# Gated cross-attention with quantised feed-forward: completion semaphore for packing the attention output, kept per batch parity

A Trainium2 kernel in raw Bass, reviewed for correctness before it was run.

## The reference

~~~python
import numpy as np
import jax
import jax.numpy as jnp
def _softmax(x, axis=-1):
    return jax.nn.softmax(x, axis=axis)
def _gelu(x):
    return jax.nn.gelu(x, approximate=True)
def _silu(x):
    return jax.nn.silu(x)
def _sigmoid(x):
    return jax.nn.sigmoid(x)
def _layernorm(x, axis=-1, eps=1e-05):
    m = jnp.mean(x, axis=axis, keepdims=True)
    v = jnp.var(x, axis=axis, keepdims=True)
    return (x - m) / jnp.sqrt(v + eps)
def _scatter_add(tgt, idx, src, axis=0):
    return tgt.at[idx].add(src)
def _segment_sum(src, seg, n):
    return jax.ops.segment_sum(src, seg, n)
kernel_name = 'mk_flamingo_gated_d1_seqx_r4_4a680b'
def setup_inputs(seed: int=0):
    np.random.seed(seed)
    _w = jnp.asarray
    def _rec_inputs():
        import jax
        import jax.numpy as jnp
        _rk = jax.random.key(seed)
        x = 7.22e-05 + 1 * jax.random.normal(jax.random.fold_in(_rk, 1), (16, 256, 256), jnp.float32)
        _lenS = 256 - jax.random.randint(jax.random.fold_in(_rk, 7), (16,), 0, max(1, 256 // 4) + 1, jnp.int32)
        _lenS2 = 256 - jax.random.randint(jax.random.fold_in(_rk, 8), (16,), 0, max(1, 256 // 4) + 1, jnp.int32)
        _ctx_1024P = jax.random.normal(jax.random.fold_in(_rk, 11), (16, 16, 256), jnp.float32)
        _ctx_1024c = jax.random.dirichlet(jax.random.fold_in(_rk, 511), 0.3 * jnp.ones((16,), jnp.float32), (16, 256))
        _ctx_1024t = jnp.einsum('bsk,bkd->bsd', _ctx_1024c, _ctx_1024P)
        _ctx_1024t = _ctx_1024t * jax.lax.rsqrt(jnp.mean(jnp.square(_ctx_1024t)) + 1e-12) * 0.953939
        ctx_1024 = 4.13588e-05 + 0.999923 * (_ctx_1024t + 0.3 * jax.random.normal(jax.random.fold_in(_rk, 611), (16, 256, 256), jnp.float32))
        _g = jax.random.normal(jax.random.fold_in(_rk, 9001), (2, 1), jnp.float32)
        _g = jnp.sign(_g) * jnp.maximum(jnp.abs(_g), 1.0) + (_g == 0) * 1.0
        g_xattn = _g[0]
        g_ffn = _g[1]
        return (x, ctx_1024, g_xattn, g_ffn)
    x, ctx_1024, g_xattn, g_ffn = _rec_inputs()
    def _L0_xattn_setup():
        import jax, jax.numpy as jnp
        import numpy as np
        EMBED_DIM = 256
        NUM_HEADS = 16
        HEAD_DIM = EMBED_DIM // NUM_HEADS
        key = jax.random.key(seed)
        ks = jax.random.split(key, 11)
        B, S, D = (4, 512, EMBED_DIM)
        scale = 1.0 / np.sqrt(D)
        inp = {'Q': jax.random.normal(ks[0], (B, S, D), jnp.float32), 'K': jax.random.normal(ks[1], (B, S, D), jnp.float32), 'V': jax.random.normal(ks[2], (B, S, D), jnp.float32), 'Wq': jax.random.normal(ks[3], (D, D), jnp.float32) * scale, 'bq': jax.random.normal(ks[4], (D,), jnp.float32) * 0.01, 'Wk': jax.random.normal(ks[5], (D, D), jnp.float32) * scale, 'bk': jax.random.normal(ks[6], (D,), jnp.float32) * 0.01, 'Wv': jax.random.normal(ks[7], (D, D), jnp.float32) * scale, 'bv': jax.random.normal(ks[8], (D,), jnp.float32) * 0.01, 'Wo': jax.random.normal(ks[9], (D, D), jnp.float32) * scale, 'bo': jax.random.normal(ks[10], (D,), jnp.float32) * 0.01}
        return inp
    _L0_xattn_all = _L0_xattn_setup()
    _L0_xattn_in = {k: v for k, v in _L0_xattn_all.items() if k in ('Wq', 'bq', 'Wk', 'bk', 'Wv', 'bv', 'Wo', 'bo')}
    del _L0_xattn_all
    def _L0_ffn_setup():
        import jax, jax.numpy as jnp
        import numpy as np
        BLOCK = 32
        W_BITS = 4
        ACT_BITS = 16
        def act_qdq(x):
            qmax = 2.0 ** (ACT_BITS - 1) - 1.0
            scale = jnp.maximum(jnp.max(jnp.abs(x)) / qmax, 1e-12)
            return jnp.clip(jnp.round(x / scale), -qmax - 1.0, qmax) * scale
        def fixed_qdq_u16(x):
            scale = 1.0 / 65536.0
            return jnp.clip(jnp.round(x / scale), 0.0, 65535.0) * scale
        def lpbq_dequant(w):
            O, I = w.shape
            qmax = 2.0 ** (W_BITS - 1) - 1.0
            wb = w.reshape(O, I // BLOCK, BLOCK)
            s = jnp.maximum(jnp.max(jnp.abs(wb), axis=-1, keepdims=True) / qmax, 1e-12)
            wq = jnp.clip(jnp.round(wb / s), -qmax - 1.0, qmax) * s
            return wq.reshape(O, I)
        key = jax.random.key(seed)
        k1, k2, k3, k4 = jax.random.split(key, 4)
        B, S, H, I = (2, 1024, 256, 768)
        x = jax.random.normal(k1, (B, S, H), jnp.float32)
        w_gate = jax.random.normal(k2, (I, H), jnp.float32) * 0.02
        w_up = jax.random.normal(k3, (I, H), jnp.float32) * 0.02
        w_down = jax.random.normal(k4, (H, I), jnp.float32) * 0.02
        return {'x': x, 'w_gate': w_gate, 'w_up': w_up, 'w_down': w_down}
    _L0_ffn_all = _L0_ffn_setup()
    _L0_ffn_in = {k: v for k, v in _L0_ffn_all.items() if k in ('w_gate', 'w_up', 'w_down')}
    del _L0_ffn_all
    return {'x': x, 'ctx_1024': ctx_1024, 'g_xattn': g_xattn, 'g_ffn': g_ffn, 'L0_xattn_Wq': _L0_xattn_in['Wq'], 'L0_xattn_bq': _L0_xattn_in['bq'], 'L0_xattn_Wk': _L0_xattn_in['Wk'], 'L0_xattn_bk': _L0_xattn_in['bk'], 'L0_xattn_Wv': _L0_xattn_in['Wv'], 'L0_xattn_bv': _L0_xattn_in['bv'], 'L0_xattn_Wo': _L0_xattn_in['Wo'], 'L0_xattn_bo': _L0_xattn_in['bo'], 'L0_ffn_w_gate': _L0_ffn_in['w_gate'], 'L0_ffn_w_up': _L0_ffn_in['w_up'], 'L0_ffn_w_down': _L0_ffn_in['w_down']}
def reference(x, ctx_1024, g_xattn, g_ffn, L0_xattn_Wq, L0_xattn_bq, L0_xattn_Wk, L0_xattn_bk, L0_xattn_Wv, L0_xattn_bv, L0_xattn_Wo, L0_xattn_bo, L0_ffn_w_gate, L0_ffn_w_up, L0_ffn_w_down):
    import jax
    import jax.numpy as jnp
    def _L0_xattn_ref(Q, K, V, Wq, bq, Wk, bk, Wv, bv, Wo, bo):
        import jax, jax.numpy as jnp
        import numpy as np
        EMBED_DIM = 256
        NUM_HEADS = 16
        HEAD_DIM = EMBED_DIM // NUM_HEADS
        B, S, D = Q.shape
        H, Hd = (NUM_HEADS, HEAD_DIM)
        q = Q @ Wq.T + bq
        k = K @ Wk.T + bk
        v = V @ Wv.T + bv
        q = q.reshape(B, S, H, Hd).transpose(0, 2, 1, 3)
        k = k.reshape(B, S, H, Hd).transpose(0, 2, 1, 3)
        v = v.reshape(B, S, H, Hd).transpose(0, 2, 1, 3)
        scores = jnp.einsum('bhqd,bhkd->bhqk', q, k) / jnp.sqrt(jnp.float32(Hd))
        attn = jax.nn.softmax(scores, axis=-1)
        out = jnp.einsum('bhqk,bhkd->bhqd', attn, v)
        out = out.transpose(0, 2, 1, 3).reshape(B, S, D)
        return out @ Wo.T + bo
    def _L0_ffn_ref(x, w_gate, w_up, w_down):
        import jax, jax.numpy as jnp
        import numpy as np
        BLOCK = 32
        W_BITS = 4
        ACT_BITS = 16
        def act_qdq(x):
            qmax = 2.0 ** (ACT_BITS - 1) - 1.0
            scale = jnp.maximum(jnp.max(jnp.abs(x)) / qmax, 1e-12)
            return jnp.clip(jnp.round(x / scale), -qmax - 1.0, qmax) * scale
        def fixed_qdq_u16(x):
            scale = 1.0 / 65536.0
            return jnp.clip(jnp.round(x / scale), 0.0, 65535.0) * scale
        def lpbq_dequant(w):
            O, I = w.shape
            qmax = 2.0 ** (W_BITS - 1) - 1.0
            wb = w.reshape(O, I // BLOCK, BLOCK)
            s = jnp.maximum(jnp.max(jnp.abs(wb), axis=-1, keepdims=True) / qmax, 1e-12)
            wq = jnp.clip(jnp.round(wb / s), -qmax - 1.0, qmax) * s
            return wq.reshape(O, I)
        x = act_qdq(x)
        up = act_qdq(x @ lpbq_dequant(w_up).T)
        gate = act_qdq(x @ lpbq_dequant(w_gate).T)
        sig = fixed_qdq_u16(jax.nn.sigmoid(gate))
        gate = act_qdq(gate * sig)
        o = act_qdq(gate * up)
        return o @ lpbq_dequant(w_down).T
    x = x + jnp.tanh(g_xattn[0]) * _L0_xattn_ref(_layernorm(x, axis=-1), ctx_1024, ctx_1024, L0_xattn_Wq, L0_xattn_bq, L0_xattn_Wk, L0_xattn_bk, L0_xattn_Wv, L0_xattn_bv, L0_xattn_Wo, L0_xattn_bo)
    x = x + jnp.tanh(g_ffn[0]) * _L0_ffn_ref(_layernorm(x, axis=-1), L0_ffn_w_gate, L0_ffn_w_up, L0_ffn_w_down)
    return x
_drawn_inputs = setup_inputs
def setup_inputs(seed=0):
    import zlib
    import numpy as np
    out = dict(_drawn_inputs(seed))
    spreads = {}
    factors = {'L0_xattn_bq': 35.621, 'L0_xattn_bk': 64.0, 'L0_xattn_bv': 8.0, 'L0_xattn_bo': 7.816}
    for name, (base, spread) in spreads.items():
        noise = np.random.default_rng([zlib.crc32(name.encode()), seed]).standard_normal(out[name].shape)
        drawn = base * np.exp(spread * noise) if base else spread * noise
        out[name] = jnp.asarray(drawn.astype(out[name].dtype))
    for name, factor in factors.items():
        out[name] = (out[name] * factor).astype(out[name].dtype)
    return out
~~~

## The kernel before

This version failed with a semaphore race:

~~~text
SemaphoreRace: SP (I-191) increments semaphore 174:packed from 64 to 80 and is not ordered after Pool (I-6374)'s wait for it >= 64, which can be met by SP (I-154) (incremented it to 16), SP (I-155) (incremented it to 32), SP (I-156) (incremented it to 48), SP (I-157) (incremented it to 64) and also by SP (I-155) (incremented it to 32), SP (I-156) (incremented it to 48), SP (I-157) (incremented it to 64) and this update: on hardware the wait may pass after either.
~~~

Parts that the change does not touch are left out, as marked.

~~~python
from contextlib import ExitStack
import concourse.bass as bass
from concourse import mybir
ALU = mybir.AluOpType
ACT = mybir.ActivationFunctionType
AX = mybir.AxisListType
F32 = mybir.dt.float32
F16 = mybir.dt.float16
I16 = mybir.dt.int16
I32 = mybir.dt.int32
U16 = mybir.dt.uint16
RMAX = bass.bass_isa.ReduceOp.absmax
P = 128
EPS = 1e-5
WS = 16.0
FS = 256.0
MS = 64.0
HD = 16
NH = 16
PAIRS = NH // 2
QMAX = 32767.0
BLOCK = 32
LEVELS = 65536.0
def attention(nc, t, x, ctx, out):
    NB, S, D = x.shape
    KT = S // P
    UNITS = PAIRS * KT
    STEPS = range(-44, PAIRS * NB + 34)
    QA = 4
    TURN, Q, K, V, TOP0, TOP1, PROJ = -22, -19, -17, -15, -4, 0, 27
    PREP = (-15, PAIRS * (NB - 1), PAIRS * (NB - 1) + 5)
# ... lines 32 to 34 left out
    rec_dram = nc.dram_tensor("rec_dram", (2, 4, 4 * S), F32, kind="Internal").ap()
    with ExitStack() as es:
        def sb(name, shape, dt):
            return es.enter_context(nc.sbuf_tensor(name, shape, dt))
        def pb(name, shape, dt):
            return es.enter_context(nc.psum_tensor(name, shape, dt))
        def sem(name):
            return es.enter_context(nc.semaphore(name))
# ... lines 43 to 65 left out
        mv = sb("mv", [P, KT, 2], F32)
        ve = sb("ve", [P, KT], F32)
        rstd = sb("rstd", [P, KT], F32)
        xh = sb("xh", [P, 2, S], F16)
        xl = sb("xl", [P, 2, S], F16)
        ch = sb("ch", [P, 2, S], F16)
        cl = sb("cl", [P, 2, S], F16)
        qk = sb("qk", [P, 4, 2, S], F16)
        kst = sb("kst", [97, 3, PAIRS, S], F16)
        qst = sb("qst", [97, 3, 2, PAIRS, S], F16)
        vt = sb("vt", [P, 3, KT, NH, 32], F32)
        negm = sb("negm", [P, 2, KT, NH], F32)
        mrow = sb("mrow", [8, 2, S], F16)
        pt = sb("pt", [P, 2, 2, KT, 2, S], F32)
        ot = sb("ot", [P, 2, 2, 2, S], F32)
        den = sb("den", [P, 32], F32)
        rec = sb("rec", [P, 32], F32)
        recb = sb("recb", [P, 2, S], F32)
        at = sb("at", [P, 2, 2, S], F32)
        ah = sb("ah", [P, 2, S], F16)
        al = sb("al", [P, 2, S], F16)
        xr = sb("xr", [P, 2, KT, D], F32)
        xb = sb("xb", [P, KT, D], F32)
        y = sb("y", [P, KT, D], F32)
        stats2 = sb("stats2", [P, KT, 6], F32)
        mv2 = sb("mv2", [P, KT, 2], F32)
        ve2 = sb("ve2", [P, KT], F32)
        rstd2 = sb("rstd2", [P, KT], F32)
        lmaxs = sb("lmaxs", [P, NB], F32)
        lmax = sb("lmax", [P, 1], F32)
        F = t["w_gate"].shape[0]
        NW = F * D // P
        NBLK = NW // BLOCK
        wstage = sb("wstage", [P, NW], F32)
        wn = (wstage[:], wfall[:].rearrange("p n t d -> p (n t d)"), wstage[:])
        wi = sb("wi", [P, NW], I16)
        bm = sb("bm", [P, NBLK], F32)
        bs = sb("bs", [P, NBLK], F32)
        bi = sb("bi", [P, NBLK], F32)
        bf = sb("bf", [P, NBLK], F32)
        wq = sb("wq", [P, 2, 2, NW], F16)
        s_ps = [pb(f"s_ps{i}", [P, 2, S], F32) for i in range(2)]
        st_ps = [pb(f"st_ps{i}", [P, 2, S], F32) for i in range(3)]
        pv_ps = pb("pv_ps", [P, 2, S], F32)
        misc = [pb(f"misc{i}", [P, 2, S], F32) for i in range(2)]
        ident_set = sem("ident_set")
        vt_set = sem("vt_set")
        ones_set = sem("ones_set")
        qst_zeroed = sem("qst_zeroed")
        half_set = sem("half_set")
        w_loaded = sem("w_loaded")
        b_loaded = sem("b_loaded")
        bo_loaded = sem("bo_loaded")
        g_loaded = sem("g_loaded")
        wo_loaded = sem("wo_loaded")
        weights_high = sem("weights_high")
        weights_low = sem("weights_low")
        wo_high = sem("wo_high")
        wo_low = sem("wo_low")
        bias_scaled = sem("bias_scaled")
        gate_done = sem("gate_done")
        gate_scaled = sem("gate_scaled")
        bv_spread = sem("bv_spread")
        bvo_done = sem("bvo_done")
        ident16_set = sem("ident16_set")
        wn_loaded = [sem(f"wn_loaded{i}") for i in range(3)]
        blk_max = sem("blk_max")
        blk_scaled = sem("blk_scaled")
        blk_inv = sem("blk_inv")
        w_int = sem("w_int")
        w_clipped = sem("w_clipped")
        w_real = sem("w_real")
        w_high = sem("w_high")
        w_low = sem("w_low")
        w_turned = sem("w_turned")
        w_kept = sem("w_kept")
        x_loaded = [sem(f"x_loaded{i}") for i in range(3)]
        c_loaded = [sem(f"c_loaded{i}") for i in range(2)]
        stats_done = sem("stats_done")
        mv_done = sem("mv_done")
        ve_done = sem("ve_done")
        rstd_done = sem("rstd_done")
        xn_ready = sem("xn_ready")
        xt_done = sem("xt_done")
        xh_done = sem("xh_done")
        xl_done = sem("xl_done")
        ch_done = sem("ch_done")
        cl_done = sem("cl_done")
        q_done = sem("q_done")
        qh_done = sem("qh_done")
        ql_done = sem("ql_done")
        k_done = sem("k_done")
        kh_done = sem("kh_done")
        kl_done = sem("kl_done")
        v_done = sem("v_done")
        v_taken = sem("v_taken")
        stack_loaded = [sem(f"stack_loaded{i}") for i in range(2)]
        s_done = sem("s_done")
        max_done = sem("max_done")
        top_turned = [sem(f"top_turned{i}") for i in range(2)]
        top_done = [sem(f"top_done{i}") for i in range(2)]
        top_loaded = [sem(f"top_loaded{i}") for i in range(2)]
        st_done = sem("st_done")
        exp_done = sem("exp_done")
        pv_done = sem("pv_done")
        ot_taken = sem("ot_taken")
        den_loaded = sem("den_loaded")
        rec_done = sem("rec_done")
        rec_written = sem("rec_written")
        rec_loaded = sem("rec_loaded")
        packed = sem("packed")
        at_done = sem("at_done")
        ah_done = sem("ah_done")
        al_done = sem("al_done")
        xr_loaded = [sem(f"xr_loaded{i}") for i in range(2)]
        xb_done = sem("xb_done")
        o_done = sem("o_done")
        y_done = sem("y_done")
        y_stored = sem("y_stored")
        stats2_done = sem("stats2_done")
        mv2_done = sem("mv2_done")
        ve2_done = sem("ve2_done")
        rstd2_done = sem("rstd2_done")
        ln_done = sem("ln_done")
        lnmax_done = sem("lnmax_done")
        lmax_done = sem("lmax_done")
        all_done = sem("all_done")
        def late(b):
            return -6 if b >= NB - 2 else 0
        def batch(g, off):
            b, rest = divmod(g - off, PAIRS)
            return b if rest == 0 and 0 <= b < NB else None
        def ending(g, off):
            for b in range(NB):
                if g == PAIRS * b + off + late(b):
                    return b
        def before(g, off):
            return min(max(-(-(g - off) // PAIRS), 0), NB)
        def bank(g):
            return misc[(7 * (g // PAIRS) + (0, 1, 2, 3, 4, 5, 5, 6)[g % PAIRS]) % 2]
        block = es.enter_context(nc.Block())
        @block.sync
        def _(sp):
            def load_x(b):
                if b >= 3:
                    sp.wait_ge(xn_ready, b - 2)
                sp.dma_start(xt[:, b % 3], xv[b]).then_inc(x_loaded[b % 3], 16)
            def load_c(b):
                if b >= 2:
                    sp.wait_ge(cl_done, b - 1)
                    sp.wait_ge(ch_done, b - 1)
                sp.dma_start(ct[:, b % 2], cv[b]).then_inc(c_loaded[b % 2], 16)
            def load_weights(i):
                name, cols = (("w_gate", D), ("w_up", D), ("w_down", F))[i]
                sp.dma_start(wn[i].rearrange("p (f d) -> p f d", d=cols),
                             t[name].rearrange("(f p) d -> p f d", p=P)).then_inc(wn_loaded[i], 16)
            def stack_q(b):
                n = b % 3
                sp.wait_ge(ql_done, b + 1)
                if b >= 3:
                    sp.wait_ge(st_done, UNITS * (b - 2))
                sp.wait_ge(qst_zeroed, min(b + 1, 3))
                for r in range(2):
                    for d, i in enumerate((0, 0, 1)):
                        lo = 32 * d + r
                        sp.dma_start(qst[lo:lo + 31:2, n, r].rearrange("p j q -> p (j q)"),
                                     qk[r:P:2, i].rearrange("p h q -> p (h q)")).then_inc(stack_loaded[b % 2], 16)
            def stack_k(b):
                n = b % 3
                sp.wait_ge(kl_done, b + 1)
                for d, i in enumerate((2, 3, 2)):
                    sp.dma_start(kst[32 * d:32 * d + 32, n].rearrange("p j q -> p (j q)"),
                                 qk[:, i].rearrange("p h q -> p (h q)")).then_inc(stack_loaded[b % 2], 16)
            def load_tops(b, hf):
                sp.wait_ge(top_done[hf], b + 1)
                for r in range(2):
                    sp.dma_start(qst[96:97, b % 3, r, QA * hf:QA * hf + QA, :], mrow[QA * r:QA * r + QA, hf, :]
                                 ).then_inc(top_loaded[hf], 16)
            load_x(0)
            for n in "qkv":
                sp.dma_start(wf[n], t["w" + n].rearrange("(t p) e -> p t e", p=P)).then_inc(w_loaded, 16)
            load_c(0)
            load_x(1)
            sp.dma_start(bqk[:, 0, :], t["bq"]).then_inc(b_loaded, 16)
            sp.dma_start(bqk[:, 1, :], t["bk"]).then_inc(b_loaded, 16)
            load_c(1)
            load_weights(0)
            sp.dma_start(gx[:], t["gx"].rearrange("(o d) -> o d", o=1).broadcast_to((P, 1))).then_inc(g_loaded, 16)
            sp.dma_start(gf[:], t["gf"].rearrange("(o d) -> o d", o=1).broadcast_to((P, 1))).then_inc(g_loaded, 16)
            sp.dma_start(bo[:], t["bo"].rearrange("(o d) -> o d", o=1).broadcast_to((P, D))).then_inc(bo_loaded, 16)
            sp.dma_start(wof[:], t["wo"]).then_inc(wo_loaded, 16)
            sp.dma_start(bvc[:], t["bv"]).then_inc(wo_loaded, 16)
            for g in STEPS:
                if (b := batch(g, -32)) is not None and b >= 2:
                    load_c(b)
                if (b := batch(g, -15)) is not None:
                    stack_k(b)
                if (b := batch(g, 1)) is not None:
                    load_tops(b, 1)
                if (b := batch(g, 10)) is not None:
                    sp.wait_ge(ot_taken, 2 * b + 2)
                    if b:
                        sp.wait_ge(rec_done, b)
                    sp.dma_start(den[:], ot[HD:P:32, b % 2].rearrange("p v u q -> p (v u q)")).then_inc(den_loaded, 16)
                if (b := batch(g, 11)) is not None:
                    sp.wait_ge(rec_done, b + 1)
                    sp.dma_start(rec_dram[b % 2].rearrange("c (g w) -> (c g) w", w=32), rec[:]).then_inc(rec_written, 16)
                    sp.wait_ge(den_loaded, 16 * (b + 1))
                    if b >= 2:
                        sp.wait_ge(at_done, b - 1)
                    for c in range(4):
                        sp.dma_start(ot[32 * c + HD:32 * c + 32, b % 2, 0], ot[32 * c:32 * c + HD, b % 2, 1]
                                     ).then_inc(packed, 16)
                if (b := batch(g, 12)) is not None:
                    sp.wait_ge(rec_written, 16 * (b + 1))
                    sp.dma_start(recb[:].rearrange("p u q -> p (u q)"),
                                 rec_dram[b % 2].rearrange("c (v o w) -> (c v) o w", v=2, o=1).broadcast_to((8, HD, 2 * S))
                                 ).then_inc(rec_loaded, 16)
                    if b >= 2:
                        sp.wait_ge(xb_done, b - 1)
                    sp.dma_start(xr[:, b % 2], xv[b]).then_inc(xr_loaded[b % 2], 16)
                if (b := batch(g, -44)) is not None and b >= 2:
                    load_x(b)
                if (b := ending(g, 28)) is not None:
                    sp.wait_ge(y_done, b + 1)
                    sp.dma_start(ov[b], y[:]).then_inc(y_stored, 16)
                if (b := batch(g, -3)) is not None:
                    load_tops(b, 0)
                if (b := batch(g, -17)) is not None:
                    stack_q(b)
                if g == PREP[1] - 20:
                    sp.wait_ge(weights_low, 3)
                    load_weights(1)
                if g == PREP[2] - 20:
                    sp.wait_ge(w_low, 1)
                    load_weights(2)
            sp.wait_ge(y_stored, 16 * NB)
        @block.tensor
        def _(pe):
            def split_product(o, lh, ll, rh, rl):
                terms = [(l, r, k) for l, r in ((lh, rh), (lh, rl), (ll, rh)) for k in range(2)]
                for n, (l, r, k) in enumerate(terms):
                    mm = nc.tensor.matmul(o, l(k), r(k), start=n == 0, stop=n == len(terms) - 1)
                return mm
            def project(to, nm, xh_, xl_, done):
                for e in range(2):
                    mm = split_product(to[:, e, :], lambda k: wh[nm][:, k, e * P:(e + 1) * P],
                                       lambda k: wl[nm][:, k, e * P:(e + 1) * P],
                                       lambda k: xh_[:, k, :], lambda k: xl_[:, k, :])
                mm.then_inc(done, 1)
            def turn_tops(b, hf, to):
                for tt in range(KT):
                    mm = nc.tensor.transpose(to[0:8, 0, tt * P:(tt + 1) * P],
                                             negm[:, b % 2, tt, 8 * hf:8 * hf + 8], ident[:])
                mm.then_inc(top_turned[hf], 1)
            def turn_weights(i, k):
                part, half_ = k // 2, k % 2
                pe.wait_ge(w_high, i + 1)
                pe.wait_ge(w_low, i + 1)
                if 4 * i + k >= 2:
                    pe.wait_ge(w_kept, 4 * i + k - 1)
                to = (s_ps if i else st_ps)[k % 2][:].rearrange("p a b -> p (a b)").bitcast(F16)
                for f in range(6):
                    if i < 2:
                        at0 = f * D + half_ * P
                    else:
                        at0 = f % 2 * F + (3 * half_ + f // 2) * P
                    mm = nc.tensor.transpose(to[:, f * P:(f + 1) * P], wq[:, i % 2, part, at0:at0 + P], t["ident16"][:])
                mm.then_inc(w_turned, 1)
            def values(b, u):
                pe.wait_ge(exp_done, UNITS * b + 2 * KT * (u + 1))
                if u % 2 == 0:
                    pe.wait_ge(ot_taken, 2 * b + u // 2)
                if u == 0:
                    pe.wait_ge(v_taken, b + 1)
                for kt in range(KT):
                    for c in range(4):
                        mm = nc.tensor.matmul(pv_ps[32 * c:32 * c + 32, u % 2, :],
                                              vt[:, b % 3, kt, 8 * (c // 2) + 2 * u + c % 2, :],
                                              pt[:, u % 2, c // 2, kt, c % 2, :],
                                              start=kt == 0, stop=kt == KT - 1)
                mm.then_inc(pv_done, 1)
            pe.wait_ge(ident_set, 2)
            for g in STEPS:
                it, j = divmod(g, PAIRS)
                if 0 <= it + 1 < NB:
                    b = it + 1
                    if j == 0:
                        pe.wait_ge(stack_loaded[b % 2], 144 * (b // 2 + 1))
                    for tt in range(KT):
                        u = UNITS * b + KT * j + tt
                        if u >= 2:
                            pe.wait_ge(max_done, u - 1)
                        for r in range(2):
                            mm = nc.tensor.matmul(s_ps[tt][:, r, :], qst[0:96, b % 3, r, j, tt * P:(tt + 1) * P],
                                                  kst[0:96, b % 3, j, :], start=True, stop=True)
                        mm.then_inc(s_done, 1)
                if 0 <= it < NB:
                    b = it
                    if g == 0:
                        pe.wait_ge(ones_set, 1)
                        pe.wait_ge(w_kept, 4)
                    if j == 0:
                        pe.wait_ge(top_loaded[0], 32 * (b + 1))
                    if j == QA:
                        pe.wait_ge(top_loaded[1], 32 * (b + 1))
                    for kt in range(KT):
                        u = UNITS * b + KT * j + kt
                        if u >= 3:
                            pe.wait_ge(exp_done, u - 2)
                        nc.tensor.matmul(st_ps[u % 3][:], kst[:, b % 3, j, kt * P:(kt + 1) * P],
                                         qst[:, b % 3, :, j, :], start=True, stop=True).then_inc(st_done, 1)
                if (b := batch(g, V)) is not None:
                    pe.wait_ge(kl_done, before(g, K))
                    pe.wait_ge(v_taken, b)
                    pe.wait_ge(cl_done, b + 1)
                    pe.wait_ge(weights_low, 3)
                    to = bank(g)
                    for tt in range(KT):
                        mm = split_product(to[:, tt, :], lambda k: ch[:, k, tt * P:(tt + 1) * P],
                                           lambda k: cl[:, k, tt * P:(tt + 1) * P],
                                           lambda k: wh["v"][:, k, :], lambda k: wl["v"][:, k, :])
                    mm.then_inc(v_done, 1)
# ... lines 389 to 624 left out
                    nc.vector.tensor_tensor(xl[:], bank(PAIRS * b + TURN)[:], xh[:], ALU.subtract).then_inc(xl_done, 1)
                if (b := ending(g, 28)) is not None:
                    dve.wait_ge(o_done, b + 1)
                    dve.wait_ge(xb_done, b + 1)
                    if b:
                        dve.wait_ge(y_stored, 16 * b)
                        dve.wait_ge(ln_done, KT * b)
                    frm = bank(PAIRS * b + PROJ + late(b))
                    nc.vector.scalar_tensor_tensor(out=y[:], in0=frm[:], scalar=tgs[:, 0:1], in1=xb[:],
                                                   op0=ALU.mult, op1=ALU.add).then_inc(y_done, 1)
                if (b := ending(g, 29)) is not None:
                    dve.wait_ge(y_done, b + 1)
                    for tt in range(KT):
                        nc.vector.bn_stats(stats2[:, tt, :], y[:, tt, :]).then_inc(stats2_done, 1)
                    dve.wait_ge(stats2_done, KT * (b + 1))
                    for tt in range(KT):
                        nc.vector.bn_aggr(mv2[:, tt, :], stats2[:, tt, :]).then_inc(mv2_done, 1)
                if (b := ending(g, 30)) is not None and b >= NB - 2:
                    dve.wait_ge(rstd2_done, b + 1)
                    for tt in range(KT):
                        nc.vector.tensor_scalar(t["lnall"][:, b, tt * D:(tt + 1) * D], y[:, tt, :], mv2[:, tt, 0:1],
                                                rstd2[:, tt:tt + 1], ALU.subtract, ALU.mult).then_inc(ln_done, 1)
                if (b := ending(g, 34)) is not None:
                    dve.wait_ge(ln_done, KT * (b + 1))
                    nc.vector.tensor_reduce(lmaxs[:, b:b + 1], t["lnall"][:, b, :], AX.X, ALU.max,
                                            apply_absolute_value=True).then_inc(lnmax_done, 1)
                if (b := batch(g, -18)) is not None:
                    dve.wait_ge(qh_done, b + 1)
                    low(0, bank(PAIRS * b + Q), ql_done)
                if (b := batch(g, -33)) is not None and b:
                    normal_stats(b)
                if g == -14:
                    dve.wait_ge(wo_loaded, 32)
                    nc.vector.tensor_copy(bvw[:], bvc[:].rearrange("p (u o) -> p u o", o=1).broadcast_to((P, 2, P))
                                          ).then_inc(bv_spread, 1)
                    dve.wait_ge(ident_set, 2)
                    nc.vector.tensor_copy(t["ident16"][:], ident[:]).then_inc(ident16_set, 1)
                if g == -10:
                    dve.wait_ge(gate_done, 1)
                    nc.vector.tensor_scalar(tgs[:], tg[:], 1.0 / WS, None, ALU.mult).then_inc(gate_scaled, 1)
                    dve.wait_ge(bvo_done, 1)
                    dve.wait_ge(bo_loaded, 16)
                    nc.vector.tensor_tensor(tbo[:], pv_ps[:, 0, :], bo[:], ALU.add).then_inc(gate_scaled, 1)
                    dve.wait_ge(gate_scaled, 2)
                    nc.vector.tensor_scalar(tbo[:], tbo[:], tg[:, 0:1], None, ALU.mult).then_inc(gate_scaled, 1)
                    dve.wait_ge(wo_high, 1)
                    nc.vector.scalar_tensor_tensor(out=wol[:], in0=wof[:], scalar=WS, in1=woh[:], op0=ALU.mult,
                                                   op1=ALU.subtract).then_inc(wo_low, 1)
                for i in range(3):
                    if g == PREP[i]:
                        block_scales(i)
                    if g == PREP[i] + 1:
                        to_integers(i)
                    if g == PREP[i] + 2:
                        from_integers(i)
                    if g == PREP[i] + 4:
                        low_weights(i)
            dve.wait_ge(lnmax_done, NB)
            nc.vector.tensor_reduce(lmax[:], lmaxs[:], AX.X, ALU.max).then_inc(lmax_done, 1)
        @block.gpsimd
        def _(pool):
            def root(var, eps_out, out_, first, second, b):
                nc.gpsimd.tensor_scalar(eps_out[:], var, EPS, 1.0, ALU.add, ALU.mult).then_inc(first, 1)
                pool.wait_ge(first, b + 1)
                nc.gpsimd.tensor_tensor(out_[:], eps_out[:], half[:], ALU.pow).then_inc(second, 1)
            def normalise(b):
                pool.wait_ge(mv_done, KT * (b + 1))
                root(mv[:, :, 1], ve, rstd, ve_done, rstd_done, b)
                if b:
                    pool.wait_ge(rstd_done, b + 1)
                    pool.wait_ge(xt_done, b)
                    for tt in range(KT):
                        op = nc.gpsimd.tensor_scalar(xn[:, tt, :], xt[:, b % 3, tt, :], mv[:, tt, 0:1],
                                                     rstd[:, tt:tt + 1], ALU.subtract, ALU.mult)
                    op.then_inc(xn_ready, 1)
            nc.gpsimd.memset(ident[:], 0.0).then_inc(ident_set, 1)
            pool.wait_ge(ident_set, 1)
            nc.gpsimd.affine_select(out=ident[:], in_=ident[:], compare_op=ALU.not_equal, fill=1.0, base=0,
                                    pattern=[[-1, P]], channel_multiplier=1).then_inc(ident_set, 1)
            nc.gpsimd.memset(qst[:, 0].rearrange("p r j q -> p (r j q)").bitcast(I32), 0).then_inc(qst_zeroed, 1)
            pool.wait_ge(half_set, 1)
            normalise(0)
            nc.gpsimd.memset(vt[:, :, :, :, HD:32], 0.0).then_inc(vt_set, 1)
            pool.wait_ge(vt_set, 1)
            nc.gpsimd.memset(vt[:, :, :, :, HD:HD + 1], 1.0).then_inc(vt_set, 1)
            for g in STEPS:
                if (b := ending(g, 26)) is not None:
                    if b == 0:
                        pool.wait_ge(gate_scaled, 3)
                    pool.wait_ge(xr_loaded[b % 2], 16 * (b // 2 + 1))
                    pool.wait_ge(y_done, b)
                    nc.gpsimd.tensor_tensor(xb[:], xr[:, b % 2], tbo[:].rearrange("p (o d) -> p o d", o=1).broadcast_to((P, KT, D)),
                                            ALU.add).then_inc(xb_done, 1)
                if (b := ending(g, 30)) is not None:
                    pool.wait_ge(mv2_done, KT * (b + 1))
                    root(mv2[:, :, 1], ve2, rstd2, ve2_done, rstd2_done, b)
                    if b < NB - 2:
                        pool.wait_ge(rstd2_done, b + 1)
                        for tt in range(KT):
                            nc.gpsimd.tensor_scalar(t["lnall"][:, b, tt * D:(tt + 1) * D], y[:, tt, :], mv2[:, tt, 0:1],
                                                    rstd2[:, tt:tt + 1], ALU.subtract, ALU.mult).then_inc(ln_done, 1)
                if (b := batch(g, -29)) is not None and b:
                    normalise(b)
                if (b := batch(g, -19)) is not None:
                    pool.wait_ge(ch_done, b + 1)
                    if b:
                        pool.wait_ge(v_done, b)
                    nc.gpsimd.tensor_tensor(cl[:], ct[:, b % 2], ch[:], ALU.subtract).then_inc(cl_done, 1)
                if (b := batch(g, 16)) is not None:
                    pool.wait_ge(rec_loaded, 16 * (b + 1))
                    pool.wait_ge(packed, 64 * (b + 1))
                    if b >= 2:
                        pool.wait_ge(al_done, b - 1)
                    nc.gpsimd.tensor_tensor(at[:, b % 2], ot[:, b % 2, 0], recb[:], ALU.mult).then_inc(at_done, 1)
                if g == -11:
                    pool.wait_ge(cl_done, 2)
                    nc.gpsimd.memset(kst[96:97], MS).then_inc(ones_set, 1)
                    pool.wait_ge(ones_set, 1)
            pool.wait_ge(lmax_done, 1)
            nc.gpsimd.partition_all_reduce(t["lmaxall"][:], lmax[:], P, RMAX).then_inc(all_done, 1)
            pool.wait_ge(all_done, 1)
def feed_forward(nc, t, out):
    NB, S, D = out.shape
    F = t["w_gate"].shape[0]
    KT = S // P
    DT = D // P
    FT = F // P
    CB = 2
    CW = CB * S
    NC = NB // CB
    PR = FT // 2
    ov = out.rearrange("b (p t) d -> b p t d", t=KT)
    with ExitStack() as es:
        def sb(name, shape, dt):
            return es.enter_context(nc.sbuf_tensor(name, shape, dt))
        def sem(name):
            return es.enter_context(nc.semaphore(name))
        ident, wgt, wut, wdt = t["ident16"], t["wgt"], t["wut"], t["wdt"]
        xq = sb("xq", [P, 2, NC, DT, CW], F16)
        scal = sb("scal", [P, 16], F32)
        cmax = sb("cmax", [P, 4, NC * PR], F32)
        vmax = sb("vmax", [P, 4, 2], F32)
        gb = sb("gb", [P, NC, FT, CW], F32)
        h3 = sb("h3", [P, 2, FT, CW], F16)
        ps = es.enter_context(nc.psum_tensor("pairs", [P, 4, 2, CW], F32))
        xi = h3[:].rearrange("p d f w -> p (d f w)")[:, 0:2 * CB * KT * D].bitcast(I16).rearrange(
            "p (d b t e) -> p d b t e", d=2, b=CB, t=KT)
        words = t["lnall"]
        ia = words[:, 0:6, :].rearrange("p b c -> p (b c)").bitcast(I16).rearrange("p (d f w) -> p d f w", d=2, f=FT)
        ib = words[:, 6:12, :].rearrange("p b c -> p (b c)").bitcast(I16).rearrange("p (d f w) -> p d f w", d=2, f=FT)
        yb = words[:, 12:16, :].rearrange("p (d b) c -> p d b c", d=2)
        always = sem("f_always")
        x_int = sem("f_x_int")
        xt_turned = sem("f_xt_turned")
        xt_high = sem("f_xt_high")
        xt_low = sem("f_xt_low")
        chain = sem("f_chain")
        part_max = sem("f_part_max")
        all_max = sem("f_all_max")
        g_done = sem("f_g_done")
        g_kept = sem("f_g_kept")
        g_max = sem("f_g_max")
        qg_done = sem("f_qg_done")
        sig_done = sem("f_sig_done")
        sq_done = sem("f_sq_done")
        p2_done = sem("f_p2_done")
        p2_max = sem("f_p2_max")
        u_done = sem("f_u_done")
        u_max = sem("f_u_max")
        u2_done = sem("f_u2_done")
        qu_done = sem("f_qu_done")
        q2_done = sem("f_q2_done")
        p3_done = sem("f_p3_done")
        p3_max = sem("f_p3_max")
        q3_done = sem("f_q3_done")
        h3_done = sem("f_h3_done")
        l3_done = sem("f_l3_done")
        d_done = sem("f_d_done")
        z_done = sem("f_z_done")
        y_loaded = [sem(f"f_y_loaded{d}") for d in range(2)]
        z_stored = [sem(f"f_z_stored{d}") for d in range(2)]
        counts = {e.engine: e.alloc_register("count_ffn") for e in (nc.gpsimd, nc.sync, nc.scalar, nc.vector)}
        def held(eng, n):
            if isinstance(n, int):
                return n
            eng.reg_mov(counts[eng.engine], n)
            eng.wait_ge(always, 1)
            return counts[eng.engine]
        SX, KX, SG, KG, SU, KU, S2, K2, S3, K3, KD, TMP = range(12)
        def col(k):
            return scal[:, k:k + 1]
        def rounds(eng, first, last, body):
            with eng.Fori(first, last, 2) as i:
                for d in range(2):
                    body(i + d, d)
        def gate_rounds(eng, body):
            rounds(eng, 0, NC - 5, body)
            for c in range(NC - 4, NC):
                body(c, c % 2)
        def ahead(c, k):
            return not isinstance(c, int) or c + k < NC
        block = es.enter_context(nc.Block())
        @block.tensor
        def _(pe):
            def turn(c, d):
                pe.wait_ge(x_int, c + 1)
                bank = ps[:, 3, d].bitcast(F16)
                for e in range(DT):
                    for k in range(CB * KT):
                        mm = nc.tensor.transpose(bank[:, e * CW + k * P:e * CW + (k + 1) * P],
                                                 xi[:, d, k // KT, k % KT, e * P:(e + 1) * P].bitcast(F16), ident[:])
                mm.then_inc(xt_turned, 1)
            def products(w, c, p):
                for k in range(2):
                    f = 2 * p + k
                    terms = [(a, b, dt) for a, b in ((0, 0), (0, 1), (1, 0)) for dt in range(DT)]
                    for n, (a, b, dt) in enumerate(terms):
                        mm = nc.tensor.matmul(ps[:, p, k, :], w[:, a, dt, f * P:(f + 1) * P],
                                              xq[:, b, c, dt, :], start=n == 0, stop=n == len(terms) - 1)
                return mm
            turn(0, 0)
# ... lines 846 to 1065 left out
        @block.gpsimd
        def _(pool):
            def over_partitions(i):
                pool.wait_ge(part_max, i + 1)
                nc.gpsimd.partition_all_reduce(vmax[:, i, 1:2], vmax[:, i, 0:1], P, RMAX).then_inc(all_max, 1)
            for i in range(4):
                over_partitions(i)
            def body(c, d):
                pool.wait_ge(z_stored[d], held(pool, 8 * CB * (c - d) + 16))
                pool.dma_start(yb[:, d], ov[bass.ds(CB * c, CB)].rearrange("b p t d -> p b (t d)")
                               ).then_inc(y_loaded[d], 16)
            rounds(nc.gpsimd, 0, NC - 1, body)
# ... lines 1078 to 1089 left out
def build(nc, a, out):
    NB, S, D = out.shape
    F = a["w_gate"].shape[0]
    with ExitStack() as es:
        def sb(name, shape, dt):
            a[name] = es.enter_context(nc.sbuf_tensor(name, shape, dt))
# ... lines 1096 to 1104 left out
def kernel(x, ctx_1024, g_xattn, g_ffn, L0_xattn_Wq, L0_xattn_bq, L0_xattn_Wk, L0_xattn_bk, L0_xattn_Wv, L0_xattn_bv,
# ... lines 1106 to 1125 left out
    for name, a in arrays.items():
        a = np.ascontiguousarray(a)
        feed["in_" + name] = a
        aps[name] = nc.dram_tensor("in_" + name, a.shape, mybir.dt.from_np(a.dtype), kind="ExternalInput").ap()
    out = nc.dram_tensor("out_0", x.shape, F32, kind="ExternalOutput").ap()
# ... lines 1131 to 1134 left out
~~~

## The change

The attention output of each batch is packed by four SBUF-to-SBUF DMAs before GpSimd multiplies it by the broadcast reciprocal of the softmax denominators. The change gives even and odd batches their own `packed` semaphore, matching the two halves of `ot`. A batch's four completions then cannot be mixed with those of the next batch. GpSimd's wait becomes 64 per batch of its own parity.

~~~diff
--- before.py
+++ after.py
@@ -172,9 +172,9 @@
         den_loaded = sem("den_loaded")
         rec_done = sem("rec_done")
         rec_written = sem("rec_written")
         rec_loaded = sem("rec_loaded")
-        packed = sem("packed")
+        packed = [sem(f"packed{i}") for i in range(2)]
         at_done = sem("at_done")
         ah_done = sem("ah_done")
         al_done = sem("al_done")
         xr_loaded = [sem(f"xr_loaded{i}") for i in range(2)]
@@ -274,9 +274,9 @@
                     if b >= 2:
                         sp.wait_ge(at_done, b - 1)
                     for c in range(4):
                         sp.dma_start(ot[32 * c + HD:32 * c + 32, b % 2, 0], ot[32 * c:32 * c + HD, b % 2, 1]
-                                     ).then_inc(packed, 16)
+                                     ).then_inc(packed[b % 2], 16)
                 if (b := batch(g, 12)) is not None:
                     sp.wait_ge(rec_written, 16 * (b + 1))
                     sp.dma_start(recb[:].rearrange("p u q -> p (u q)"),
                                  rec_dram[b % 2].rearrange("c (v o w) -> (c v) o w", v=2, o=1).broadcast_to((8, HD, 2 * S))
@@ -731,9 +731,9 @@
                         pool.wait_ge(v_done, b)
                     nc.gpsimd.tensor_tensor(cl[:], ct[:, b % 2], ch[:], ALU.subtract).then_inc(cl_done, 1)
                 if (b := batch(g, 16)) is not None:
                     pool.wait_ge(rec_loaded, 16 * (b + 1))
-                    pool.wait_ge(packed, 64 * (b + 1))
+                    pool.wait_ge(packed[b % 2], 64 * (b // 2 + 1))
                     if b >= 2:
                         pool.wait_ge(al_done, b - 1)
                     nc.gpsimd.tensor_tensor(at[:, b % 2], ot[:, b % 2, 0], recb[:], ALU.mult).then_inc(at_done, 1)
                 if g == -11:
~~~

## The check

The check is the build for the chip, then a run in the instruction-level simulator with its race detector on. The run must end, and the outputs must be finite and agree with the reference within bounds. The ways it can end:

A. it passes
B. a data race: two accesses to the same memory (SBUF, PSUM or DRAM) that nothing orders, a PSUM bank conflict among them
C. a semaphore race: a wait that different increments can meet, or an increment or clear that is not ordered with a wait and can change what the wait sees
D. deadlock or hang: instructions wait on each other for ever, whether the build finds the cycle, the simulator stops, or the run times out
E. NaN or inf turns up in an output or on the way
F. wrong values: finite, but they differ from the reference by more than the check allows
G. a read of memory that was never written or still holds another tile's data, or an access out of bounds
H. the build refuses the kernel: no space, an operand or instruction that the hardware rules do not allow, or a check of the builder such as low-precision accumulation
I. the chip stops the program with an error

## The review, before the run

**The changed semaphore.** Each batch adds 4 × 16 = 64 to `packed[b % 2]`. The wait is `pool.wait_ge(packed[b % 2], 64 * (b // 2 + 1))`: 64 for b = 0 and 1, 128 for b = 2 and 3, and 512 for b = 14 and 15. The counts match.

Batch b + 2 is the next to increment the same semaphore. Its DMAs follow `sp.wait_ge(at_done, b - 1)`, which for batch 2 is `at_done >= 1`. GpSimd raises that only after its own `packed` wait for batch 0, so the reported race is closed. The same wait protects `ot[:, b % 2, 0]`. One more semaphore is no space problem, since `packed` was number 174 and few follow it.

**What the old message says about the rest.** I-191 is batch 1's first packing DMA. The tool found it unordered after GpSimd's wait for batch 0. SP had already waited `rec_done >= 2` and `den_loaded >= 32` there, so neither wait carries knowledge of GpSimd's step-16 work on batch 0. Batch 1 has no `at_done` wait, because that is under `if b >= 2`.

**recb (least trust).** `recb` is `[P, 2, S]`; the 2 is the half u of the heads, not a double buffer. The DMA at `batch(g, 12)` writes all of it for every batch. GpSimd reads all of it in `nc.gpsimd.tensor_tensor(at[:, b % 2], ot[:, b % 2, 0], recb[:], ALU.mult)`.

Batch 0 is read at g = 16 and batch 1's load is issued at g = 20. SP does nothing between batch 1's packing (g = 19) and that load except `sp.wait_ge(rec_written, 16 * (b + 1))`. That semaphore is raised by SP's own earlier DMA into `rec_dram`. The load therefore has no more knowledge of GpSimd than I-191 had, and it is not ordered after the batch-0 multiply.

SP's other recent waits do not help:
- `load_c(6)` at g = 16 needs `cl_done >= 5`, which GpSimd signals at g = 13.
- `stack_k(4)` and `load_tops(2, 1)` at g = 17 wait for `kl_done` and `top_done[1]`, produced before or independently of `at` for batch 0.
- `load_x(8)` comes after the `recb` load in step 20.

For later batches `at_done >= b - 1` covers only batches 0 to b − 2, one too few for a single buffer. The load needs `at_done >= b`.

**rec_loaded.** The same gap lets batch 1 raise it from 16 to 32 with no order against GpSimd's wait for 16. SP never waits for the first load. The Trainium skill's DMA page says that DMAs on one queue need not complete in order, so the second load alone could meet that wait. This is a semaphore race in the form just fixed. A DMA touches its destination before its completion increment, so the overwrite of `recb` should be reported first. The order of the two reports is the main doubt.

**Checked and found safe.**
- `den_loaded`: the next load waits for `rec_done >= b`.
- `rec_written`: SP waits for each batch before issuing the next write.
- `xr_loaded`: split by parity; reuse waits for `xb_done >= b - 1`.
- `stack_loaded`: 9 DMAs × 16 = 144 per batch, matching `144 * (b // 2 + 1)`.
- `top_loaded`: 2 × 16 = 32 per batch and half, matching the PE wait.
- `y_stored`: DVE waits `16 * b` before rewriting `y`.
- Packing shapes: 16 partitions to 16 partitions, [2, S] on each side, start partitions in dim 0 only.
- Deadlock: the new wait needs no producer that the old one did not need.
- Numerics: no arithmetic changed. In simulated time the `recb` overwrite probably lands after the read, so values would be right if no detector were on.

A use of `packed` in the unseen DVE or ACT code would break the build, but the old message names only GpSimd's wait.

Chances: A 7%, B 51%, C 35%, D 2%, E 1%, F 1%, G 1%, H 2%, I 0%.

Forecast: B

## The result

The version failed with a data race.

~~~text
RaceCondition: Single-core race (core 0)
WRITE(recb) without proper synchronization with prior op READ(recb) which is Pool instruction #39, but this WRITE is only synchronized with Pool instructions through #38. The current op is SDMA packets on HWDGE queue of SP (qSPDynamicHW) engines 0,1,2,3,4,5,6,7 (#97 on engine 0).
Prior Instruction I-6374 :  PL TensorTensor wait:S[packed0]>=64 out=[dt.float32@at_set:[[1024, 128], [1, 512]]] in=[dt.float32@ot_set:[[2048, 128], [1, 512]], dt.float32@recb_set:[[512, 128], [1, 512]]] op=AluOpType.mult  update:S[at_done]++1
Current Instruction I-196 :  SP DMACopy wait:S[rec_written]>=32 out=[dt.float32@recb_set:[[512, 128], [1, 1], [1, 512]]] in=[dt.float32@rec_dram_set+4096:[[512, 8], [0, 16], [1, 512]]] queue=qSPDynamicHW mode=Copy oob_is_err=True cce_op=AluOpType.bypass single_packet=False ant_dge_precooked=False  update:S[rec_loaded]+=16
~~~

## The repair

A later version passed the same check. Against the failing version:

~~~diff
--- before.py
+++ after.py
@@ -272,18 +272,20 @@
                     sp.dma_start(rec_dram[b % 2].rearrange("c (g w) -> (c g) w", w=32), rec[:]).then_inc(rec_written, 16)
                     sp.wait_ge(den_loaded, 16 * (b + 1))
                     if b >= 2:
                         sp.wait_ge(at_done, b - 1)
                     for c in range(4):
                         sp.dma_start(ot[32 * c + HD:32 * c + 32, b % 2, 0], ot[32 * c:32 * c + HD, b % 2, 1]
                                      ).then_inc(packed[b % 2], 16)
                 if (b := batch(g, 12)) is not None:
                     sp.wait_ge(rec_written, 16 * (b + 1))
+                    if b:
+                        sp.wait_ge(at_done, b)
                     sp.dma_start(recb[:].rearrange("p u q -> p (u q)"),
                                  rec_dram[b % 2].rearrange("c (v o w) -> (c v) o w", v=2, o=1).broadcast_to((8, HD, 2 * S))
                                  ).then_inc(rec_loaded, 16)
                     if b >= 2:
                         sp.wait_ge(xb_done, b - 1)
                     sp.dma_start(xr[:, b % 2], xv[b]).then_inc(xr_loaded[b % 2], 16)
                 if (b := batch(g, -44)) is not None and b >= 2:
                     load_x(b)
                 if (b := ending(g, 28)) is not None:
~~~

## Why

**The fault.** `recb = sb("recb", [P, 2, S], F32)` holds one batch. SP refills all of it for every batch at `batch(g, 12)`, and GpSimd reads all of it at `batch(g, 16)` in `nc.gpsimd.tensor_tensor(at[:, b % 2], ot[:, b % 2, 0], recb[:], ALU.mult)`. In that branch the only wait before the refill is `sp.wait_ge(rec_written, 16 * (b + 1))`. That orders the load after the write of `rec_dram`, not after GpSimd's read of the old contents.

**The message, counted out.**
- I-6374 waits `S[packed0]>=64`. With `64 * (b // 2 + 1)` on `packed[b % 2]`, only b = 0 gives 64 on `packed0`. This is batch 0's multiply, in step g = 16.
- I-196 waits `S[rec_written]>=32`. With `16 * (b + 1)`, b = 1. Its source `rec_dram_set+4096` agrees: one half of `rec_dram` is 4 × 4 × 256 = 4096 elements. This is batch 1's load, in step g = 20.

In step 19, SP waits `rec_done >= 2` and `den_loaded >= 32` for batch 1. It has no `at_done` wait there, because that one stands under `if b >= 2`. So SP's knowledge of GpSimd ends before the multiply: synchronised through #38, while the read is #39. In program order the last GpSimd compute instruction before that multiply is batch 4's `cl` subtract at g = 13, and SP's `load_c(6)` at g = 16 waits for it through `cl_done >= 5`. That fits the message, but the number #38 is not counted out here.

For b >= 2 the wait `at_done >= b - 1` proves batches 0 to b − 2 finished, which suits the two-slot `ot`. The one-slot `recb` needs batch b − 1.

**The repair.** `if b:` with `sp.wait_ge(at_done, b)` stands just before the `recb` load. `at_done` reaches b only when batch b − 1's multiply has completed, so the read precedes the overwrite on every trip. This is a cure, not a silenced check.

The same wait orders `rec_loaded`. GpSimd passes its wait for `16 * b` before that multiply, so SP's next increment now comes after it.

It adds no cycle: the later version ran to its end. Batch b − 1's multiply needs its own `rec_loaded` and `packed`, issued earlier by SP, and older `al_done` counts.

**What has nothing to do with it.** The split of `packed` removed the earlier semaphore race and did not cause this one. It is still wanted after the repair: batch 1's packing is issued in step 19, before the new wait in step 20.

**Not settled.** No run shows whether the detector would also have reported `rec_loaded` had this race not come first. Nor does any run show whether the values were wrong.

## On a chip

Yes, it could do harm: if GpSimd fell behind, batch 1's reciprocals could land in `recb` while batch 0's multiply still read it, giving finite but wrong attention values, with nothing in the kernel to report it. This rests on the code and the race message, which show no order between the two, and on the Trainium skill's architecture overview, which calls unsynchronised concurrent access to the same memory a real hazard. No chip run is shown, so how often the timing would allow it is open.

## The review in hindsight

The review was right in letter, buffer and pair of instructions. The deciding step was reading the shape: "the 2 is the half u of the heads, not a double buffer". It then went through most of SP's recent waits up to batch 1's load and found none that covers batch 0's multiply. It did not name the step-18 waits on `ot_taken` and `rec_done`, but I-191 comes after them, so the old message covers them.

It used the old message well. I-191 raises `packed` from 64 to 80, so it is the fifth increment, batch 1's first packing DMA. The tool had found it unordered after GpSimd's wait for batch 0, and the review showed that SP learns nothing more about GpSimd before the load.

Its statement "The load needs `at_done >= b`" is the line the repair added. Its doubt between B and C was about report order. The run decided for the overwrite of `recb`; the `rec_loaded` race it also described was not reported, so that part stays an argument from code.

## What to carry to other kernels

When a tool reports a missing order between two engines, look at everything the later engine does after that point, not only the semaphore named: splitting the semaphore by parity fixed the count and added no order. For each buffer that is refilled every trip, count its real slots and compare with the wait before the refill. Where the buffer is read by another engine's compute, as here by GpSimd's multiply, two slots need a wait for the readers of trip b − 2, and one slot needs one for the readers of trip b − 1. Read the tile's shape and index to tell a data axis of size 2 from a double buffer.
